# A change to a kernel

A Trainium2 kernel in Tile. Each change is traced through the code before it is run; then its result is given, and at the end why.

## The inputs

From the reference program:

~~~python
kernel_name = 'mk_decoder_preln_d2_seqx_r4_78df49'
~~~

The reference program's inputs, by name, type and shape:

~~~text
x: float32 [8, 256, 512]
ctx_2048: float32 [8, 256, 512]
mask_BxS2_ik0: int32 [8, 256]
L0_attn_w_qkv: float32 [1536, 512]
L0_attn_w_out: float32 [512, 512]
L0_attn_w_c1: float32 [128, 512]
L0_attn_w_c2: float32 [1, 128]
L0_xattn_Wq: float32 [512, 512]
L0_xattn_bq: float32 [512]
L0_xattn_Wk: float32 [512, 512]
L0_xattn_bk: float32 [512]
L0_xattn_Wv: float32 [512, 512]
L0_xattn_bv: float32 [512]
L0_xattn_Wo: float32 [512, 512]
L0_xattn_bo: float32 [512]
L0_xattn_ln_gamma: float32 [512]
L0_xattn_ln_beta: float32 [512]
L0_xattn_residual_scale: float32 []
L0_ffn_gate_weight: float32 [64, 512]
L0_ffn_Wg: float32 [64, 352, 512]
L0_ffn_Wu: float32 [64, 352, 512]
L0_ffn_Wd: float32 [64, 512, 352]
L0_ffn_Sg: float32 [704, 512]
L0_ffn_Su: float32 [704, 512]
L0_ffn_Sd: float32 [512, 704]
L1_attn_in_proj_w: float32 [1284, 512]
L1_attn_conv_w: float32 [768, 4]
L1_attn_conv_b: float32 [768]
L1_attn_dt_bias: float32 [4]
L1_attn_A_log: float32 [4]
L1_attn_D: float32 [4]
L1_attn_norm_w: float32 [512]
L1_attn_out_proj_w: float32 [512, 512]
L1_xattn_gamma: float32 []
L1_ffn_Wr: float32 [512, 8]
L1_ffn_br: float32 [8]
L1_ffn_W1: float32 [512, 2048]
L1_ffn_b1: float32 [2048]
L1_ffn_W2: float32 [2048, 512]
L1_ffn_b2: float32 [512]
L1_ffn_A1: float32 [8, 16, 512]
L1_ffn_B1: float32 [8, 2048, 16]
L1_ffn_A2: float32 [8, 16, 2048]
L1_ffn_B2: float32 [8, 512, 16]
~~~

## The kernel

This version passes the check below. Parts that the changes do not touch are left out, as marked.

~~~python
from contextlib import ExitStack
import numpy as np
import concourse.bass as bass
from concourse import mybir
F32 = mybir.dt.float32
I32 = mybir.dt.int32
U32 = mybir.dt.uint32
U8 = mybir.dt.uint8
BF16 = mybir.dt.bfloat16
AF = mybir.ActivationFunctionType
ALU = mybir.AluOpType
AX = mybir.AxisListType
PSUM = bass.MemoryType.PSUM
DRAM = bass.MemoryType.DRAM
P = 128
B, S, D = 8, 256, 512
T = B * S
NT = T // P
HC = D // P
LN_EPS = 1e-5
HD = 32
SCALE = HD**-0.5
NEG = -1e30
E0, M0, CAP, TOPK, NG, TG = 64, 352, 192, 6, 8, 3
MS, MB = 704, 118
EXPERT_BLOCKS = ((0, 128), (128, 112), (240, 112))
NSLOT = E0 * CAP
NSC = NSLOT // P
BAD = 16384
NH1, NST = 4, 128
E1, F1, R1 = 8, 2048, 16
LORA = 2.0
CONST_W = {
# ... lines 34 to 37 left out
NORM_W = {"sel": 56, "spread": HC * P}
COL_W = {"bq": 4, "bk": 4, "conv_b": 6, "conv_w": 24, "norm_w": 4, "b1": 16, "end": 1}
ROW_W = {
# ... lines 41 to 43 left out
SMALL_W = {"gate": HC * E0, "wr": HC * E1, "wdt": HC * NH1}
FFN_W = {"a1": HC * P, "b2l": D}
def offsets(widths):
    at, out = 0, {}
    for name, w in widths.items():
        out[name] = (at, at + w)
        at += w
    return out
class Decoder:
    def __init__(self, ctx, tc, a, out):
        self.tc, self.nc, self.a, self.out = tc, tc.nc, a, out
        self.cpool = ctx.enter_context(tc.tile_pool(name="const", bufs=1))
        self.xpool = ctx.enter_context(tc.tile_pool(name="x", bufs=1))
        self.wpool = ctx.enter_context(tc.tile_pool(name="w", bufs=8))
        self.dram = ctx.enter_context(tc.tile_pool(name="dram", bufs=1, space=DRAM))
    def pool(self, name, bufs=2):
        return self.tc.tile_pool(name=name, bufs=bufs, reuse_waits="tile")
    def psum(self, name):
        return self.tc.tile_pool(name=name, bufs=1, space=PSUM, reuse_waits="tile")
    def bank(self, tag):
        return self.ps.tile([P, 512], F32, tag=tag, name=tag, bufs=4 if tag == "sc" else 2)
    def weight(self, src, n, w, rows=P):
        t = self.wpool.tile([P, 2048], F32, tag="w", name="w")
        v = t[:rows, : n * w].rearrange("p (n w) -> p n w", n=n)
        self.nc.sync.dma_start(v, src)
        return v
    def pin(self, ins):
        return self.tc.keep_in_program_order(ins)
    def mm(self, out, lhs, rhs, start=True, stop=True):
        self.pin(self.nc.tensor.matmul(out, lhs, rhs, start=start, stop=stop))
    def load_constants(self):
        nc, a = self.nc, self.a
        c = self.cpool.tile([P, sum(CONST_W.values())], F32, name="c_const")
# ... lines 77 to 80 left out
        for i in range(NT):
            t = self.xpool.tile([P, D], F32, name=f"x{i}")
            nc.sync.dma_start(t, a["x"][i * P : (i + 1) * P, :])
            self.x.append(t)
        c = self.cpool.tile([P, sum(COL_W.values())], F32, name="c_cols")
        nc.sync.dma_start(c, a["cols"])
        self.col = {k: c[:, lo:hi] for k, (lo, hi) in offsets(COL_W).items()}
        c = self.cpool.tile([P, sum(ROW_W.values())], F32, name="c_rows")
        nc.sync.dma_start(c, a["rows"].partition_broadcast(P))
        self.row = {k: c[:, lo:hi] for k, (lo, hi) in offsets(ROW_W).items()}
        c = self.cpool.tile([P, sum(SMALL_W.values())], F32, name="c_small")
        nc.sync.dma_start(c, a["small"])
        self.small = {k: c[:, lo:hi] for k, (lo, hi) in offsets(SMALL_W).items()}
        self.nhalf = self.cpool.tile([P, 16], F32, name="c_nhalf")
        nc.vector.memset(self.nhalf, -0.5)
    def stage_constants(self, pool, name, widths):
        c = pool.tile([P, sum(widths.values())], F32, name=name)
        self.nc.sync.dma_start(c, self.a[name])
        return {k: c[:, lo:hi] for k, (lo, hi) in offsets(widths).items()}
    def rsqrt(self, pool, v, eps, tag):
        nc = self.nc
        n = v.shape[1]
        e = pool.tile([P, n], F32, tag=tag + "e", name=tag + "e")
        nc.vector.tensor_scalar(e, v, eps, None, ALU.add)
        r = pool.tile([P, n], F32, tag=tag + "r", name=tag + "r")
        nc.gpsimd.tensor_tensor(r, e, self.nhalf[:, :n], ALU.pow)
        return r
    def layernorm(self, pool, src, dst=None):
        nc = self.nc
        st = pool.tile([P, 6], F32, tag="ln_st", name="ln_st")
        nc.vector.bn_stats(st, src)
        mv = pool.tile([P, 2], F32, tag="ln_mv", name="ln_mv")
        nc.vector.bn_aggr(mv, st)
        r = self.rsqrt(pool, mv[:, 1:2], LN_EPS, "ln")
        if dst is None:
            dst = pool.tile([P, D], F32, tag="xn", name="xn", bufs=3)
        nc.vector.tensor_scalar(dst, src, mv[:, 0:1], r, ALU.subtract, ALU.mult)
        return dst
    def transpose(self, src, dst, n=HC):
        nc = self.nc
        t = self.bank("pt")
        for c in range(n):
            nc.tensor.transpose(t[:, c * P : (c + 1) * P], src[:, c * P : (c + 1) * P], self.ident)
        nc.any.tensor_copy(dst, t[:, : n * P].rearrange("p (c t) -> p c t", c=n))
    def project(self, out, lhs, rhs, n=HC):
        for c in range(n):
            self.nc.tensor.matmul(out, lhs(c), rhs(c), start=c == 0, stop=c == n - 1)
    def nan_clean(self, pool, src, tag, late=False, bufs=2):
        nc = self.nc
        shape = list(src.shape)
        fin = pool.tile(shape, U8, tag="fin", name="fin")
        nc.vector.tensor_scalar(fin, src, 0.0, 0.0, ALU.mult, ALU.is_equal)
        pos = pool.tile(shape, F32, tag="pos", name="pos", bufs=1)
        nc.gpsimd.tensor_scalar(pos, src, 0.0, 1e4, ALU.max, ALU.min)
        got = pool.tile(shape, F32, tag=tag, name=tag, bufs=bufs)
        nc.vector.tensor_scalar(got, src, 0.0, -1e4, ALU.min, ALU.max)
        (nc.gpsimd if late else nc.vector).tensor_tensor(got, got, pos, ALU.add)
        nc.vector.copy_predicated(got, fin, src)
        return got
    def diag(self, pool, r, n, tag="dg"):
        d = pool.tile([P, n, P], F32, tag=tag, name=tag, bufs=3)
        self.nc.gpsimd.tensor_tensor(
            d,
            self.ident.unsqueeze(1).to_broadcast([P, n, P]),
            r.unsqueeze(2).to_broadcast([P, n, P]),
            ALU.mult,
        )
        return d
    def l0_attention(self):
        nc, a = self.nc, self.a
        LEAD = 10
        W = 3 * P // 2
# ... lines 153 to 156 left out
        wo = self.weight(a["wout0"].rearrange("(c p) o -> p c o", p=P), HC, D)
        head = lambda j: slice(j * HD, (j + 1) * HD)
        half = lambda h: slice(h * S, (h + 1) * S)
        pairs = [i ^ 1 for i in range(32)]
        with ExitStack() as ctx:
# ... lines 162 to 164 left out
            bank = lambda: ps.tile([P, D], F32, tag="mm", name="mm", bufs=2)
            identb = one.tile([P, P], BF16, name="identb")
            nc.vector.tensor_copy(identb, self.ident)
            minus = one.tile([P, HC, P], BF16, name="minus")
# ... lines 169 to 171 left out
            at = self.stage_constants(one, "norm", NORM_W)
            sel, spread = at["sel"], at["spread"]
            made = {b: {} for b in range(B)}
            def product(terms):
                for n, (out, lhs, rhs) in enumerate(terms):
                    self.mm(out, lhs, rhs, start=n == 0, stop=n == len(terms) - 1)
            def open_mm(out, lhs, rhs, start, stop):
                self.pin(nc.tensor.matmul(out, lhs, rhs, start=start, stop=stop, skip_group_check=True))
            def normal(b):
                made[b]["xn"] = [self.layernorm(pool, self.x[2 * b + i]) for i in range(2)]
            def turn(b):
                xnT = pool.tile([P, HC, S], F32, tag="xnT", name="xnT")
                for i, xn in enumerate(made[b]["xn"]):
                    t = bank()
                    for c in range(HC):
                        blk = slice(c * P, (c + 1) * P)
                        self.pin(nc.tensor.transpose(t[:, blk], xn[:, blk], self.ident))
                    nc.scalar.copy(xnT[:, :, i * P : (i + 1) * P], t.rearrange("p (c t) -> p c t", c=HC))
                made[b]["xnT"] = xnT
            def features(b, name, o):
# ... lines 192 to 201 left out
                got = pool.tile([P, D], F32, tag=f"{name}{o}", name=f"{name}{o}", bufs=3)
                nc.scalar.copy(got, t)
                turned = pool.tile([P, D], F32, tag="turned", name="turned")
# ... lines 205 to 209 left out
            def values(b, i):
                t = bank()
                product([(t, made[b]["xnT"][:, c, i * P : (i + 1) * P], wv[:, c, :]) for c in range(HC)])
                v = made[b][f"v{i}"] = pool.tile([P, D], F32, tag=f"v{i}", name=f"v{i}", bufs=3)
                nc.scalar.copy(v, t)
            def step(n):
# ... lines 216 to 218 left out
                if b1 < B:
                    g, h = divmod(s1, 2)
                    q, k, o = made[b1][f"q{g // 2}"], made[b1][f"k{g // 2}"], g % 2 * S
                    sc = ps.tile([P, 2, D], F32, tag="s", name="s")
# ... lines 223 to 225 left out
                if 0 <= n and b2 < B:
# ... lines 227 to 229 left out
                    st = ps.tile([P, 2, D], F32, tag="st", name="st")
# ... lines 231 to 236 left out
                if b1 < B:
                    if s1 == 0:
                        made[b1]["m"] = pool.tile([P, 2, 4, HC], F32, tag="m", name="m", bufs=6)
                    g, h = divmod(s1, 2)
                    for j in (2 * h, 2 * h + 1):
                        for i, (lo, hi) in enumerate(((0, P), (P, P + W))):
                            seen = pool.tile([P, W], F32, tag="seen", name="seen")
# ... lines 244 to 249 left out
                if 0 <= n and b2 < B:
# ... lines 251 to 256 left out
                    if h == 1:
                        made[b2][g] = pool.tile([P, 4, W + P], F32, tag="e", name="e", bufs=3)
# ... lines 259 to 261 left out
            def split(b):
                parts = pool.tile([P, 2, P], BF16, tag="parts", name="parts")
# ... lines 264 to 266 left out
                for n in range(3):
                    at = cols[:, :, :, n : n + 3 * HC : 3]
                    nc.vector.tensor_copy(at, m)
                    if n < 2:
                        rest = pool.tile([P, 2, 4, HC], F32, tag="m", name="m", bufs=6)
# ... lines 272 to 274 left out
            def turn_maxima(b):
                t = ps.tile([P, 2 * D], BF16, tag="mm", name="mt", bufs=2)
                for i in range(2):
                    self.pin(nc.tensor.transpose(t[:, i * P : (i + 1) * P], made[b]["parts"][:, i, :], identb))
                mT = made[b]["mT"] = pool.tile([P, S], BF16, tag="mT", name="mT")
                nc.scalar.copy(mT, t[:, :S])
            def outputs(b, g, which):
                w = made[b]
                e = w[g]
                if which == "acc":
                    if g % 2 == 0:
                        w["acc"] = ps.tile([P, D], F32, tag="acc", name="acc")
                    first, o, lhs = g % 2 == 0, g % 2 * S, lambda i, j: w[f"v{i}"][:, (4 * g + j) * HD : (4 * g + j + 1) * HD]
                else:
                    if g == 0:
                        w["sums"] = ps.tile([P, S], F32, tag="sums", name="sums")
# ... lines 291 to 297 left out
                if which == "acc" and g % 2 == 1:
                    w[f"o{g // 2}"] = o = pool.tile([P, D], F32, tag=f"o{g // 2}", name=f"o{g // 2}")
                    nc.scalar.copy(o, w["acc"])
                if which == "sums" and g == 3:
                    w["r"] = r = pool.tile([P, S], F32, tag="r", name="r")
                    nc.vector.reciprocal(r, w["sums"])
            def divide(b, o):
                w = made[b]
                t = bank()
                for h in range(2):
                    g = 2 * o + h
                    self.mm(t[:, half(h)], spread[:, g * P : (g + 1) * P], w["r"])
                nc.vector.tensor_tensor(w[f"o{o}"], w[f"o{o}"], t, ALU.mult)
            def result(b, i):
                w = made[b]
                t = bank()
                product([
                    (t, w[f"o{c // 2}"][:, c % 2 * S + i * P : c % 2 * S + (i + 1) * P], wo[:, c, :])
                    for c in range(HC)
                ])
                x = self.x[2 * b + i]
                nc.vector.tensor_tensor(x, x, t, ALU.add)
# ... lines 320 to 329 left out
            for n in range(-16, 8 * B + 18):
                if n >= -LEAD:
                    step(n)
                for lag, which in ((2, "acc"), (3, "sums")):
                    p = n - lag
                    if p >= 0 and p < 8 * B and p % 2 == 1:
                        outputs(p // 8, p % 8 // 2, which)
                for d, work in between[n % 8]:
                    if 0 <= n // 8 + d < B:
                        work(n // 8 + d)
    def l0_cross(self, front):
# ... lines 341 to 344 left out
        LO, HI = float(np.exp(np.float32(-50.0))), float(np.exp(np.float32(50.0)))
        head = lambda j: slice(j * HD, (j + 1) * HD)
        half = lambda h: slice(h * S, (h + 1) * S)
        with ExitStack() as ctx:
            one = ctx.enter_context(self.pool("b0c", 1))
            pool = ctx.enter_context(self.pool("b0"))
            ps = ctx.enter_context(self.psum("b0p"))
            bank = lambda: ps.tile([P, D], F32, tag="mm", name="mm", bufs=2)
            res = one.tile([P, 1], F32, name="res")
            nc.vector.tensor_scalar(res, self.row["res"], 0.0, 0.3, ALU.max, ALU.min)
            mi = one.tile([P, 2 * B], I32, name="mi")
            nc.sync.dma_start(mi, a["maskT"])
            upper = one.tile([P, 2 * B], F32, name="upper")
            nc.vector.tensor_copy(upper, mi)
            nc.vector.tensor_scalar(upper, upper, 0.5, HI, ALU.is_gt, ALU.mult)
            nc.vector.tensor_scalar(upper, upper, LO, None, ALU.max)
            at = self.stage_constants(one, "norm", NORM_W)
            sel, spread = at["sel"], at["spread"]
            made = {b: {} for b in range(B)}
            moe = front(one, pool, bank)
            def product(terms):
                for n, (out, lhs, rhs) in enumerate(terms):
                    self.mm(out, lhs, rhs, start=n == 0, stop=n == len(terms) - 1)
            def context(b):
                made[b]["ct"] = []
                for c in range(HC // 2):
                    t = pool.tile([P, 2 * S], F32, tag="raw", name="raw")
                    nc.sync.dma_start(
                        t.rearrange("p (c t) -> p c t", c=2),
                        a["ctxT"][2 * c * P : 2 * (c + 1) * P, half(b)].rearrange("(c p) t -> p c t", p=P),
                    )
                    made[b]["ct"].append(self.nan_clean(pool, t, f"ct{c}", True, 1))
            def normal(b):
                made[b]["xn"] = [pool.tile([P, D], F32, tag="xn", name="xn", bufs=3) for _ in range(2)]
                for i, xn in enumerate(made[b]["xn"]):
                    self.layernorm(pool, self.x[2 * b + i], xn)
            def turn(b):
                xnT = pool.tile([P, HC, S], F32, tag="xnT", name="xnT", bufs=1)
                for i, xn in enumerate(made[b]["xn"]):
                    t = bank()
                    for c in range(HC):
                        blk = slice(c * P, (c + 1) * P)
                        self.pin(nc.tensor.transpose(t[:, blk], xn[:, blk], self.ident))
                    nc.scalar.copy(xnT[:, :, i * P : (i + 1) * P], t.rearrange("p (c t) -> p c t", c=HC))
                made[b]["xnT"] = xnT
            def features(b, name, o):
                w, bias = (wq, "bq") if name == "q" else (wk, "bk")
                t = bank()
                raw = pool.tile([P, 2 * S], F32, tag="raw", name="raw")
                for h in range(2):
                    n = 2 * o + h
                    if name == "q":
                        src = [made[b]["xnT"][:, c, :] for c in range(HC)]
                    else:
                        src = [made[b]["ct"][c // 2][:, half(c % 2)] for c in range(HC)]
                    product([(t[:, half(h)], w[:, c, n * P : (n + 1) * P], src[c]) for c in range(HC)])
                for h in range(2):
                    n = 2 * o + h
                    nc.scalar.activation(
                        raw[:, half(h)], t[:, half(h)], AF.Identity, bias=self.col[bias][:, n : n + 1]
                    )
                made[b][f"{name}{o}"] = self.nan_clean(pool, raw, f"{name}{o}", True)
            def values(b, i):
                t = bank()
                ct = made[b]["ct"]
                product([
                    (t, ct[c // 2][:, c % 2 * S + i * P : c % 2 * S + (i + 1) * P], wv[:, c, :])
                    for c in range(HC)
                ])
                raw = pool.tile([P, D], F32, tag="raw", name="raw")
                nc.vector.tensor_tensor(raw, t, self.row["bv"], ALU.add)
                made[b][f"v{i}"] = self.nan_clean(pool, raw, f"v{i}", True)
            def scores(b, s):
                g, kc = divmod(s, 2)
                w, o = made[b], g % 2 * S
                q, k = w[f"q{g // 2}"], w[f"k{g // 2}"]
                if kc == 0:
                    w["st"] = ps.tile([P, 4, 2, S], F32, tag="st", name="st")
                st = w["st"]
                for j in range(4):
                    self.mm(st[:, j, kc, :], k[head(j), o + kc * P : o + (kc + 1) * P], q[head(j), o : o + S])
                e = pool.tile([P, 4, S], F32, tag="e", name="e", bufs=3)
                nc.scalar.activation(e, st[:, :, kc, :], AF.Exp, scale=SCALE)
                low = pool.tile([P, 4, S], F32, tag="low", name="low", bufs=1)
                nc.vector.tensor_scalar(low, e, 1.0, LO, ALU.min, ALU.max)
                nc.vector.scalar_tensor_tensor(e, e, 1.0, low, ALU.max, ALU.mult)
                nc.vector.tensor_scalar(e, e, upper[:, 2 * b + kc : 2 * b + kc + 1], None, ALU.min)
                w[s] = e
            def outputs(b, s):
                g, kc = divmod(s, 2)
                w = made[b]
                e = w.pop(s)
                if s % 4 == 0:
                    w["acc"] = ps.tile([P, D], F32, tag="acc", name="acc")
                if s == 0:
                    w["sums"] = ps.tile([P, S], F32, tag="sums", name="sums")
                for j in range(4):
                    h = slice((4 * g + j) * HD, (4 * g + j + 1) * HD)
                    self.mm(w["acc"][head(j), half(g % 2)], w[f"v{kc}"][:, h], e[:, j, :], kc == 0, kc == 1)
                for j in range(4):
                    self.mm(w["sums"][head(j), :], sel[:, 24 - 8 * g : 56 - 8 * g], e[:, j, :], s == 0, s == 7)
                if s % 4 == 3:
                    w[f"o{g // 2}"] = o = pool.tile([P, D], F32, tag=f"o{g // 2}", name=f"o{g // 2}", bufs=2 - g // 2)
                    nc.scalar.copy(o, w["acc"])
                if s == 7:
                    w["r"] = r = pool.tile([P, S], F32, tag="r", name="r", bufs=1)
                    nc.scalar.copy(r, w["sums"])
                    nc.vector.scalar_tensor_tensor(r, r, 1e-8, r, ALU.mult, ALU.add)
                    nc.vector.reciprocal(r, r)
            def divide(b, o):
                w = made[b]
                t = bank()
                for h in range(2):
                    g = 2 * o + h
                    self.mm(t[:, half(h)], spread[:, g * P : (g + 1) * P], w["r"])
                nc.vector.tensor_tensor(w[f"o{o}"], w[f"o{o}"], t, ALU.mult)
            def result(b, i):
# ... lines 462 to 467 left out
                raw = pool.tile([P, D], F32, tag="raw", name="raw")
                nc.vector.tensor_tensor(raw, t, self.row["bo"], ALU.add)
                d = self.nan_clean(pool, raw, "d")
                mu = pool.tile([P, 1], F32, tag="mu", name="mu")
                nc.scalar.activation(d, d, AF.Copy, scale=res, accum_out=mu)
                nc.vector.tensor_scalar(mu, mu, -1.0 / D, None, ALU.mult)
                nc.scalar.activation(d, d, AF.Identity, bias=mu)
                var = pool.tile([P, 1], F32, tag="var", name="var")
                nc.scalar.activation(raw, d, AF.Square, accum_out=var)
                nc.vector.tensor_scalar(var, var, 1.0 / D, None, ALU.mult)
                r = self.rsqrt(pool, var, LN_EPS, "ln")
                nc.scalar.activation(d, d, AF.Copy, scale=r)
                nc.gpsimd.tensor_tensor(d, d, self.row["ln_g"], ALU.mult)
                nc.gpsimd.tensor_tensor(d, d, self.row["ln_b"], ALU.add)
                x = self.x[2 * b + i]
                nc.gpsimd.tensor_tensor(x, x, d, ALU.add)
            context(0)
            normal(0)
# ... lines 486 to 518 left out
    def l0_moe(self, outer):
        nc, a = self.nc, self.a
        xn_d = self.dram.tile([T, D], F32, name="xn_d")
        y_d = self.dram.tile([NSLOT, D], F32, name="y_d")
        keep = outer.enter_context(self.pool("c0k", 1))
        topw = keep.tile([P, NT, 8], F32, name="topw")
        read = keep.tile([P, TOPK, NT], I32, name="read")
        slots = keep.tile([P, NSC], I32, name="slots")
# ... lines 527 to 530 left out
        def combine(pool, b):
            for i in (2 * b, 2 * b + 1):
                for k in range(TOPK):
                    y = pool.tile([P, D], F32, tag="ye", name="ye", bufs=6)
                    nc.gpsimd.indirect_dma_start(
                        y, None, y_d, bass.IndirectOffsetOnAxis(ap=read[:, k, i : i + 1], axis=0)
                    )
                    nc.vector.scalar_tensor_tensor(
                        self.x[i], y, topw[:, i, k : k + 1], self.x[i], ALU.mult, ALU.add
                    )
        return combine
    def l0_front(self, one, pool, bank, xn_d, topw, read, slots):
# ... lines 543 to 546 left out
        for n, name in (("g", "Sg"), ("u", "Su")):
            for c in range(2):
                t = self.wpool.tile([P, 2048], F32, tag="w", name="w")
# ... lines 550 to 555 left out
        for m in range(4, n_m):
            sd.append(one.tile([P, D], F32, name=f"sd{m}")[: rows(m), :])
            nc.sync.dma_start(sd[m], a["Sd"][m * MB : m * MB + rows(m), :])
        maps = [self.dram.tile([NSLOT, 1], I32, name=f"map{k}_d") for k in range(2)]
        by_lane = lambda m: m.rearrange("(p i) o -> p (i o)", p=P)
        zero = one.tile([P, NSC], I32, name="zero")
# ... lines 562 to 564 left out
        tok = one.tile([P, NT], I32, name="tok")
        nc.gpsimd.iota(tok, [[P, NT]], base=0, channel_multiplier=1)
        token = one.tile([P, NT], F32, name="token")
        nc.vector.tensor_copy(token, tok)
        nc.vector.tensor_scalar(token, token, 1.0, None, ALU.add)
        cum = one.tile([P, E0], F32, name="cum")
        nc.vector.memset(cum, 0.0)
        late = one.tile([P, E0], F32, name="late")
        nc.vector.memset(late, 0.0)
        work = {}
        def normal(b):
            work[b] = {"xn": [self.layernorm(pool, self.x[2 * b + i]) for i in range(2)]}
            for i, xn in enumerate(work[b]["xn"]):
                nc.sync.dma_start(xn_d[(2 * b + i) * P : (2 * b + i + 1) * P, :], xn)
        def turn(b):
            xnT = work[b]["xnT"] = pool.tile([P, HC, S], F32, tag="mT", name="mT", bufs=1)
            for i, xn in enumerate(work[b]["xn"]):
                t = bank()
                for c in range(HC):
                    blk = slice(c * P, (c + 1) * P)
                    self.pin(nc.tensor.transpose(t[:, blk], xn[:, blk], self.ident))
                nc.scalar.copy(xnT[:, :, i * P : (i + 1) * P], t.rearrange("p (c t) -> p c t", c=HC))
        def route(b):
            w = work[b]
            gate = self.small["gate"].rearrange("p (c e) -> p c e", c=HC)
            t = bank()
            lo = t[:, : 2 * E0].rearrange("p (i e) -> p i e", i=2)
            for i in range(2):
                for c in range(HC):
                    self.mm(lo[:, i, :], w["xnT"][:, c, i * P : (i + 1) * P], gate[:, c, :], c == 0, c == HC - 1)
            w["topi"] = topi = pool.tile([P, 2, 8], F32, tag="topi", name="topi")
            w["sel"] = self.l0_choose(pool, lo, topw[:, 2 * b : 2 * b + 2, :], topi)
        def slot(b):
            w = work[b]
            t = bank()
            pos = pool.tile([P, 2, E0], F32, tag="pos_e", name="pos_e", bufs=1)
# ... lines 601 to 608 left out
            past = pool.tile([P, 2, E0], F32, tag="past", name="past", bufs=1)
# ... lines 610 to 615 left out
            hit = pool.tile([P, 4, S], F32, tag="low", name="hit", bufs=1)
# ... lines 617 to 622 left out
            both = pool.tile([P, 2, TOPK], F32, tag="both", name="both")
            nc.vector.tensor_reduce(both, hit, AX.X, ALU.add)
            code = pool.tile([P, 2, TOPK], I32, tag="code", name="code")
# ... lines 626 to 636 left out
        def lanes(code, shape, tag, n=P):
            new = lambda name: pool.tile(shape, I32, tag=tag + name, name=tag + name)[:n]
            lane, col, write, far = (new(name) for name in ("lane", "col", "write", "far"))
            nc.vector.tensor_scalar(lane, code, P - 1, None, ALU.bitwise_and)
            nc.vector.tensor_scalar(col, code, 7, P - 1, ALU.logical_shift_right, ALU.bitwise_and)
            nc.vector.scalar_tensor_tensor(write, lane, float(NSC), col, ALU.mult, ALU.add)
            nc.vector.tensor_scalar(far, code, BAD, None, ALU.bitwise_and)
            nc.vector.tensor_tensor(write, write, far, ALU.add)
            return write
        def last():
# ... lines 647 to 649 left out
            who = pool.tile([P, 1], F32, tag="who", name="who")
            nc.vector.tensor_reduce(who[:E0], t[:E0, P : 2 * P], AX.X, ALU.max)
            nc.vector.tensor_scalar(who[:E0], who[:E0], -1.0, None, ALU.add)
            tok = pool.tile([P, 1], I32, tag="whoi", name="whoi")
            nc.vector.tensor_copy(tok[:E0], who[:E0])
            at = pool.tile([P, 1], F32, tag="at", name="at")
            nc.vector.tensor_scalar(at[:E0], t[:E0, :1], float(CAP), float(BAD), ALU.is_lt, ALU.mult)
            nc.vector.tensor_scalar(at[:E0], at[:E0], self.col["end"][:E0], None, ALU.add)
            code = pool.tile([P, 1], I32, tag="whoc", name="whoc")
# ... lines 659 to 664 left out
            parts = [pool.tile([P, NSC], I32, tag=f"part{k}", name=f"part{k}", bufs=1) for k in range(2)]
# ... lines 666 to 668 left out
        def hidden(b, m):
            w = work[b]
            if m == 0:
                w["hT"] = pool.tile([P, n_m, S], F32, tag="hT", name="hT", bufs=1)
# ... lines 673 to 680 left out
            act = pool.tile([P, S], F32, tag="act", name="act")
            nc.scalar.activation(act[:n], t[:n, :S], AF.Silu)
            nc.vector.tensor_tensor(w["hT"][:n, m, :], act[:n], t[:n, S:], ALU.mult)
        def down(b, i):
            t = bank()
            for m in range(n_m):
                self.mm(t, work[b]["hT"][: rows(m), m, i * P : (i + 1) * P], sd[m], m == 0, m == n_m - 1)
            x = self.x[2 * b + i]
            nc.vector.tensor_tensor(x, x, t, ALU.add)
# ... lines 690 to 693 left out
    def softmax(self, pool, logits, n, tag):
        nc = self.nc
        m = pool.tile([P, 1], F32, tag=tag + "m", name=tag + "m")
        nc.vector.tensor_reduce(m, logits, AX.X, ALU.max, negate=True)
        e = pool.tile([P, n], F32, tag=tag + "x", name=tag + "x")
        s = pool.tile([P, 1], F32, tag=tag + "s", name=tag + "s")
        nc.scalar.activation(e, logits, AF.Exp, bias=m, accum_out=s)
        r = pool.tile([P, 1], F32, tag=tag + "r", name=tag + "r")
        nc.vector.reciprocal(r, s)
        nc.vector.tensor_scalar(e, e, r, None, ALU.mult)
        return e
    def l0_choose(self, pool, logits, topw, topi):
# ... lines 706 to 708 left out
        new = lambda tag, w, dt=F32: pool.tile([P, 2, w], dt, tag=tag, name=tag, bufs=1)
# ... lines 710 to 741 left out
        sel = new("sel", E0)
# ... lines 743 to 746 left out
    def l0_experts(self, pool, xn_d, slots, y_d):
        nc, a = self.nc, self.a
        state = {}
        def gather(pair, n):
            w = state.setdefault(pair, {})
            if n == 0:
                w["xgT"] = pool.tile([P, HC, 2 * CAP], F32, tag="xgT", name="xgT")
            xg = pool.tile([P, D], F32, tag="xg", name="xg", bufs=6)
            i = 3 * pair + n
            nc.gpsimd.indirect_dma_start(
                xg, None, xn_d, bass.IndirectOffsetOnAxis(ap=slots[:, i : i + 1], axis=0)
            )
            w[n] = xg
        def turn(pair, n):
            w = state[pair]
            t = self.bank("pt")
            for c in range(HC):
                blk = slice(c * P, (c + 1) * P)
                self.pin(nc.tensor.transpose(t[:, blk], w[n][:, blk], self.ident))
            nc.any.tensor_copy(w["xgT"][:, :, n * P : (n + 1) * P], t.rearrange("p (c t) -> p c t", c=HC))
        def load(pair, h):
            e = 2 * pair + h
            w = state[pair]
            w["g", h] = self.weight(a["Wg"][e].rearrange("p (c m) -> p c m", c=HC), HC, M0)
            w["u", h] = self.weight(a["Wu"][e].rearrange("p (c m) -> p c m", c=HC), HC, M0)
            t = self.wpool.tile([P, 2048], F32, tag="w", name="w")
            wd = w["d", h] = t[:, : 3 * D].rearrange("p (n w) -> p n w", n=3)
            nc.sync.dma_start(wd[:, 0, :], a["Wd"][e, :P, :])
            nc.sync.dma_start(wd[:112, 1:, :], a["Wd"][e, P:, :].rearrange("(c p) o -> p c o", p=112))
            w["a", h] = pool.tile([P, 3, CAP], F32, tag="aT", name="aT", bufs=4)
        def hidden(pair, h, m):
# ... lines 778 to 786 left out
            act = pool.tile([P, CAP], F32, tag="act", name="act", bufs=3)
            nc.scalar.activation(act[:n_m], ps[:n_m, :CAP], AF.Silu)
            nc.vector.tensor_tensor(w["a", h][:n_m, m, :], act[:n_m], ps[:n_m, S : S + CAP], ALU.mult)
        def first(pair, h):
            w = state[pair]
            ps = self.bank("mm")
            for m, (_, n_m) in enumerate(EXPERT_BLOCKS):
                self.mm(ps, w["a", h][:n_m, m, :P], w["d", h][:n_m, m, :], m == 0, m == 2)
            e = 2 * pair + h
            y = pool.tile([P, D], F32, tag="yo", name="yo", bufs=4)
            nc.any.tensor_copy(y, ps)
            nc.sync.dma_start(y_d[e * CAP : e * CAP + P, :], y)
        def last(pair):
# ... lines 800 to 807 left out
            y = pool.tile([P, D], F32, tag="yo", name="yo", bufs=4)
# ... lines 809 to 816 left out
        late = []
# ... lines 818 to 835 left out
    def l1_mamba(self, combine):
# ... lines 837 to 846 left out
        with ExitStack() as ctx:
# ... lines 848 to 850 left out
            bank = lambda tag: ps.tile([P, D], F32, tag=tag, name=tag, bufs=4 if tag == "sc" else 2)
            ea = one.tile([P, NH1], F32, name="ea")
            nc.scalar.activation(ea, self.row["A_log"], AF.Exp)
            made = {b: {} for b in range(B)}
            def product(terms):
                for n, (out, lhs, rhs) in enumerate(terms):
                    self.mm(out, lhs, rhs, start=n == 0, stop=n == len(terms) - 1)
            def normal(b):
                made[b]["xn"] = [self.layernorm(pool, self.x[2 * b + i]) for i in range(2)]
            def turn(b):
                xnT = made[b]["xnT"] = pool.tile([P, HC, S], F32, tag="xnT", name="xnT")
                for i, xn in enumerate(made[b]["xn"]):
                    t = bank("pt")
                    for c in range(HC):
                        blk = slice(c * P, (c + 1) * P)
                        self.pin(nc.tensor.transpose(t[:, blk], xn[:, blk], self.ident))
                    nc.scalar.copy(xnT[:, :, i * P : (i + 1) * P], t.rearrange("p (c t) -> p c t", c=HC))
            def convolve(b, o):
                w = made[b]
                if o == 0:
                    w["xbc"] = pool.tile([P, 6, S], F32, tag="xbc", name="xbc")
                    w["cin"] = pool.tile([P, 6, S + 3], F32, tag="cin", name="cin")
# ... lines 873 to 882 left out
                for h in range(2):
                    n = 2 * o + h
                    tap = lambda k: self.col["conv_w"][:, 4 * n + k : 4 * n + k + 1]
                    acc = pool.tile([P, S], F32, tag="acc", name="acc", bufs=3)
# ... lines 887 to 892 left out
            def gate(b, i):
                w = made[b]
                t = bank("mm")
                product([(t, w["xnT"][:, c, i * P : (i + 1) * P], wz[:, c, :]) for c in range(HC)])
                z = w["z", i] = pool.tile([P, D], F32, tag=f"z{i}", name=f"z{i}")
                nc.scalar.activation(z, t, AF.Silu)
            def steps(b):
# ... lines 900 to 907 left out
                w["dA"] = pool.tile([P, 2, NH1], F32, tag="dA", name="dA")
# ... lines 909 to 911 left out
            def begin(b, i):
                w = made[b]
                tok = slice(i * P, (i + 1) * P)
                xb = pool.tile([P, 2, P], F32, tag="xb", name="xb")
# ... lines 916 to 920 left out
                tri = pool.tile(wide, F32, tag="tri", name="tri", bufs=1)
# ... lines 922 to 926 left out
                mT = pool.tile(wide, F32, tag="mT", name="mT")
                nc.vector.tensor_tensor(mT, heads(gram), each(self.le), ALU.mult)
                L = pool.tile(wide, F32, tag="L", name="L", bufs=1)
                nc.scalar.activation(L, heads(seg), AF.Exp)
                xdt = pool.tile(wide, F32, tag="xdt", name="xdt")
                nc.gpsimd.tensor_tensor(xdt, each(xb[:, 0, :]), across(w["dt"][:, i, :]), ALU.mult)
                nc.gpsimd.tensor_tensor(mT, mT, L, ALU.mult)
                y = pool.tile(wide, F32, tag="y", name="y")
                nc.gpsimd.tensor_tensor(y, each(xb[:, 0, :]), across(self.row["D"]), ALU.mult)
                pc = bank("pt")
                self.mm(pc[:, :NH1], self.le if i else self.gt, dA)
                dec = pool.tile([P, NH1], F32, tag="dec", name="dec")
                nc.scalar.activation(dec, pc[:, :NH1], AF.Exp)
                if i == 0:
                    left = pool.tile(wide, F32, tag="left", name="left", bufs=1)
# ... lines 942 to 944 left out
            def scan(b, i):
# ... lines 946 to 948 left out
                if i == 0:
                    pst = bank("sc")
                    self.mm(pst, w["bs"], w["left"].rearrange("p h n -> p (h n)"))
                    w["state"] = pool.tile(wide, F32, tag="state", name="state", bufs=1)
# ... lines 953 to 957 left out
                if i == 1:
# ... lines 959 to 961 left out
                    off = pool.tile(wide, F32, tag="off", name="off", bufs=1)
# ... lines 963 to 965 left out
                ms = pool.tile([P, NH1], F32, tag="ms", name="ms")
                sq = pool.tile([P, P], F32, tag="sq", name="sq")
# ... lines 968 to 971 left out
            def scale(b, i):
                y = made[b]["chunk", i][2]
                nc.vector.tensor_tensor(y, y, across(made[b]["gn", i]), ALU.mult)
            def flip(b, i):
                w = made[b]
                y = w["chunk", i][2]
                t = bank("pt")
                for h in range(NH1):
                    self.pin(nc.tensor.transpose(t[:, h * P : (h + 1) * P], y[:, h, :], self.ident))
                yT = w["yT", i] = pool.tile(wide, F32, tag="yT", name="yT")
                nc.vector.tensor_tensor(yT, heads(t), across(self.col["norm_w"]), ALU.mult)
            def result(b, i):
                yT = made[b]["yT", i]
                t = bank("mm")
                product([(t, yT[:, c, :], wo[:, c, :]) for c in range(HC)])
                x = self.x[2 * b + i]
                nc.vector.tensor_tensor(x, x, t, ALU.add)
# ... lines 989 to 998 left out
    def softplus(self, pool, ps):
        nc = self.nc
        t = lambda tag: pool.tile([P, 2, NH1], F32, tag=tag, name=tag)
# ... lines 1002 to 1017 left out
    def l1_cross(self):
        nc, a = self.nc, self.a
        LEAD = 12
        with ExitStack() as ctx:
# ... lines 1022 to 1024 left out
            identb = one.tile([P, P], BF16, name="identb")
            nc.vector.tensor_copy(identb, self.ident)
            minus = one.tile([P, P], BF16, name="minus")
# ... lines 1028 to 1032 left out
            def begin(u):
                b, i = divmod(u, 2)
                if i == 0:
                    vTs[b] = pool.tile([P, HC, S], F32, tag="vT", name="vT", bufs=3)
# ... lines 1037 to 1039 left out
                k = pool.tile([P, D], F32, tag="k", name="k", bufs=4)
                nc.sync.dma_start(k, a["ctx"][b * S + i * P : b * S + (i + 1) * P, :])
                q = pool.tile([P, D], F32, tag="q", name="q", bufs=4)
                self.layernorm(pool, self.x[2 * b + i], q)
                m = pool.tile([P, HC, 4], F32, tag="m", name="m", bufs=6)
                unit[u] = dict(q=q, k=k, m=m, e={})
            def first(g):
                w, c, h = unit[g // 8], g % 8 // 2, g % 2
                got = []
                for j in (2 * h, 2 * h + 1):
                    sc = ps.tile([P, D], F32, tag="s", name="s", bufs=3)
                    self.mm(sc, w["q"][head(j), c * P : (c + 1) * P], w["k"][head(j), :])
                    got.append((w["m"][:, c, j : j + 1], sc))
                return got
            def split(u):
                parts = pool.tile([P, HC, P], BF16, tag="parts", name="parts")
                nc.gpsimd.memset(parts, 0.0)
                cols = parts.rearrange("p c (j s) -> p c j s", j=4)
                m = unit[u]["m"]
                for n in range(3):
                    nc.vector.tensor_copy(cols[:, :, :, n], m)
                    if n < 2:
                        rest = pool.tile([P, HC, 4], F32, tag="m", name="m", bufs=6)
                        nc.vector.tensor_tensor(rest, m, cols[:, :, :, n], ALU.subtract)
                        m = rest
                unit[u]["parts"] = parts
            def turn(u):
                t = ps.tile([P, 2 * D], BF16, tag="s", name="mt", bufs=3)
                for c in range(HC):
                    self.pin(nc.tensor.transpose(t[:, c * P : (c + 1) * P], unit[u]["parts"][:, c, :], identb))
                mT = pool.tile([P, D], BF16, tag="mT", name="mT")
                nc.scalar.copy(mT, t[:, :D])
                unit[u]["mT"] = mT
            def second(t):
                w, kc, h = unit[t // 8], t % 8 // 2, 1 - t % 2
                if h == 1:
                    w["e"][kc] = pool.tile([P, 4, D], F32, tag="e", name="e", bufs=3)
                got = []
                for j in (2 * h, 2 * h + 1):
                    st = ps.tile([P, D], F32, tag="st", name="st", bufs=3)
# ... lines 1080 to 1085 left out
            def outputs(u, kc, which):
                w = unit[u]
                b, i = divmod(u, 2)
                if kc == 0:
                    w[which] = ps.tile([P, D if which == "acc" else P], F32, tag=which, name=which)
# ... lines 1091 to 1102 left out
            def end(u):
                w = unit.pop(u)
                acc = pool.tile([P, D], F32, tag="o", name="o")
                nc.scalar.activation(acc, w["acc"], AF.Copy, scale=self.row["gamma"])
                r = pool.tile([P, P], F32, tag="r", name="r")
                nc.vector.reciprocal(r, w["sums"])
                ending[u] = acc, r
            def quotient(u):
                acc, r = ending.pop(u)
                t = ps.tile([P, D], F32, tag="s", name="rb", bufs=3)
                for c in range(HC):
                    blk = slice(c * P, (c + 1) * P)
                    self.mm(t[:, blk], spread[:, blk], r)
                rb = pool.tile([P, D], F32, tag="rb", name="rb")
                nc.scalar.copy(rb, t)
                nc.gpsimd.tensor_tensor(acc, acc, rb, ALU.mult)
                nc.gpsimd.tensor_tensor(self.x[u], self.x[u], acc, ALU.add)
# ... lines 1120 to 1144 left out
    def l1_ffn(self):
        nc, a = self.nc, self.a
        NF = F1 // P
        G = 2 * P
# ... lines 1149 to 1153 left out
        with ExitStack() as ctx:
            one = ctx.enter_context(self.pool("f0c", 1))
            pool = ctx.enter_context(self.pool("f0"))
            b1 = one.tile([P, F1], F32, name="b1l")
            nc.sync.dma_start(b1, a["B1"])
            a2 = one.tile([P, NF, P], F32, name="a2l")
# ... lines 1160 to 1162 left out
            b2 = one.tile([P, D], F32, name="b2")
            nc.sync.dma_start(b2, a["b2"].partition_broadcast(P))
            for g in range(T // G):
                xnT = pool.tile([P, HC, G], F32, tag="xnT", name="xnT")
                hot = [pool.tile([P, G], F32, tag=f"hot{k}", name=f"hot{k}") for k in range(2)]
                wts = [pool.tile([P, G], F32, tag=f"wts{k}", name=f"wts{k}") for k in range(2)]
                wsum = pool.tile([P, 2], F32, tag="wsum", name="wsum")
# ... lines 1170 to 1177 left out
                for k in range(2):
                    t = pool.tile([P, G], F32, tag=f"t1{k}", name=f"t1{k}")
                    nc.vector.scalar_tensor_tensor(t, ps[:, :G], LORA, hot[k], ALU.mult, ALU.mult)
                    t1.append(t)
                mix = pool.tile([P, NF, G], F32, tag="mix", name="mix", bufs=1)
                pt2 = [self.bank("pt") for _ in range(2)]
                for f in range(NF):
# ... lines 1185 to 1187 left out
                    base = pool.tile([P, G], F32, tag="base", name="base")
                    nc.any.tensor_copy(base, ps[:, :G])
                    got = []
                    for k in range(2):
                        ps = self.bank("sc")
                        nc.tensor.matmul(ps[:, :G], b1[:, cols], t1[k], start=True, stop=True)
                        h = pool.tile([P, G], F32, tag=f"h{k}", name=f"h{k}")
# ... lines 1195 to 1201 left out
                for k in range(2):
                    t = pool.tile([P, G], F32, tag=f"t2{k}", name=f"t2{k}", bufs=1)
# ... lines 1204 to 1218 left out
    def l1_route(self, pool, xnT, hot, wts, wsum, tok):
        nc = self.nc
        wr = self.small["wr"].rearrange("p (c e) -> p c e", c=HC)
        ps = self.bank("mm")
        self.project(ps[:, :E1], lambda c: xnT[:, c, :], lambda c: wr[:, c, :])
        lg = pool.tile([P, E1], F32, tag="lg", name="lg")
        nc.vector.tensor_tensor(lg, ps[:, :E1], self.row["br"], ALU.add)
        probs = self.softmax(pool, lg, E1, "r1")
        top = pool.tile([P, 8], F32, tag="top", name="top")
        nc.vector.max(top, probs)
        ti = pool.tile([P, 8], U32, tag="ti", name="ti")
        nc.vector.max_index(ti, top, probs)
        tf = pool.tile([P, 8], F32, tag="tf", name="tf")
        nc.vector.tensor_copy(tf, ti)
        nc.vector.tensor_tensor(wsum, top[:, 0:1], top[:, 1:2], ALU.add)
        for k in range(2):
            oh = pool.tile([P, E1, R1], F32, tag="oh", name="oh")
# ... lines 1236 to 1246 left out
def decode(tc, a, out):
    with ExitStack() as ctx:
        d = Decoder(ctx, tc, a, out)
        d.load_constants()
        with ExitStack() as late:
            d.l0_attention()
            combine = d.l0_moe(late)
            d.l1_mamba(combine)
        d.l1_cross()
        with d.psum("ps2") as d.ps:
            d.l1_ffn()
# ... lines 1258 to 1321 left out
def kernel(**inputs):
# ... lines 1323 to 1328 left out
    for name, v in given.items():
        arrays[f"in_{name}"] = v
        aps[name] = nc.dram_tensor(f"in_{name}", v.shape, mybir.dt.from_np(v.dtype), kind="ExternalInput").ap()
    out = nc.dram_tensor("out", (T, D), F32, kind="ExternalOutput").ap()
# ... lines 1333 to 1337 left out
~~~

## The check

Each version is built for the chip and then run in the instruction-level simulator with its race detector on. The run must end, and the outputs must be finite and agree with the reference within bounds. A version can fail by a data race, a semaphore race, a deadlock, NaN or inf, wrong values, a read of memory that it has not written, or a refusal by the build. The simulator fills memory that was never written with NaN and refuses most reads of bytes that still belong to an earlier tile. Tile gives a tile its slot at its first write; tiles of one tag take their slots in the order in which the code first writes them, while other ready work may be reordered; a deadlock over slots is found when the kernel is built.

## Change 1, to the kernel above

~~~diff
--- before.py
+++ after.py
@@ -93,6 +93,9 @@
         self.small = {k: c[:, lo:hi] for k, (lo, hi) in offsets(SMALL_W).items()}
         self.nhalf = self.cpool.tile([P, 16], F32, name="c_nhalf")
         nc.vector.memset(self.nhalf, -0.5)
+        self.low = self.cpool.tile([P, 1], F32, name="c_low")
+        nc.vector.memset(self.low, -3e38)
+        nc.vector.tensor_scalar(self.low, self.low, 10.0, None, ALU.mult)
     def stage_constants(self, pool, name, widths):
         c = pool.tile([P, sum(widths.values())], F32, name=name)
         self.nc.sync.dma_start(c, self.a[name])
@@ -125,16 +128,14 @@
     def project(self, out, lhs, rhs, n=HC):
         for c in range(n):
             self.nc.tensor.matmul(out, lhs(c), rhs(c), start=c == 0, stop=c == n - 1)
-    def nan_clean(self, pool, src, tag, late=False, bufs=2):
+    def nan_clean(self, pool, src, tag, bufs=2):
         nc = self.nc
         shape = list(src.shape)
         fin = pool.tile(shape, U8, tag="fin", name="fin")
         nc.vector.tensor_scalar(fin, src, 0.0, 0.0, ALU.mult, ALU.is_equal)
-        pos = pool.tile(shape, F32, tag="pos", name="pos", bufs=1)
-        nc.gpsimd.tensor_scalar(pos, src, 0.0, 1e4, ALU.max, ALU.min)
         got = pool.tile(shape, F32, tag=tag, name=tag, bufs=bufs)
-        nc.vector.tensor_scalar(got, src, 0.0, -1e4, ALU.min, ALU.max)
-        (nc.gpsimd if late else nc.vector).tensor_tensor(got, got, pos, ALU.add)
+        nc.vector.tensor_scalar(got, src, -1e4, 1e4, ALU.max, ALU.min)
+        nc.vector.scalar_tensor_tensor(got, src, self.low, got, ALU.is_ge, ALU.mult)
         nc.vector.copy_predicated(got, fin, src)
         return got
     def diag(self, pool, r, n, tag="dg"):
@@ -349,7 +350,7 @@
             one = ctx.enter_context(self.pool("b0c", 1))
             pool = ctx.enter_context(self.pool("b0"))
             ps = ctx.enter_context(self.psum("b0p"))
-            bank = lambda: ps.tile([P, D], F32, tag="mm", name="mm", bufs=2)
+            bank = lambda: ps.tile([P, D], F32, tag="mm", name="mm", bufs=3)
             res = one.tile([P, 1], F32, name="res")
             nc.vector.tensor_scalar(res, self.row["res"], 0.0, 0.3, ALU.max, ALU.min)
             mi = one.tile([P, 2 * B], I32, name="mi")
@@ -373,7 +374,7 @@
                         t.rearrange("p (c t) -> p c t", c=2),
                         a["ctxT"][2 * c * P : 2 * (c + 1) * P, half(b)].rearrange("(c p) t -> p c t", p=P),
                     )
-                    made[b]["ct"].append(self.nan_clean(pool, t, f"ct{c}", True, 1))
+                    made[b]["ct"].append(self.nan_clean(pool, t, f"ct{c}", 1))
             def normal(b):
                 made[b]["xn"] = [pool.tile([P, D], F32, tag="xn", name="xn", bufs=3) for _ in range(2)]
                 for i, xn in enumerate(made[b]["xn"]):
@@ -403,7 +404,7 @@
                     nc.scalar.activation(
                         raw[:, half(h)], t[:, half(h)], AF.Identity, bias=self.col[bias][:, n : n + 1]
                     )
-                made[b][f"{name}{o}"] = self.nan_clean(pool, raw, f"{name}{o}", True)
+                made[b][f"{name}{o}"] = self.nan_clean(pool, raw, f"{name}{o}")
             def values(b, i):
                 t = bank()
                 ct = made[b]["ct"]
@@ -413,7 +414,7 @@
                 ])
                 raw = pool.tile([P, D], F32, tag="raw", name="raw")
                 nc.vector.tensor_tensor(raw, t, self.row["bv"], ALU.add)
-                made[b][f"v{i}"] = self.nan_clean(pool, raw, f"v{i}", True)
+                made[b][f"v{i}"] = self.nan_clean(pool, raw, f"v{i}")
             def scores(b, s):
                 g, kc = divmod(s, 2)
                 w, o = made[b], g % 2 * S
@@ -434,21 +435,29 @@
                 g, kc = divmod(s, 2)
                 w = made[b]
                 e = w.pop(s)
-                if s % 4 == 0:
+                if kc == 0:
                     w["acc"] = ps.tile([P, D], F32, tag="acc", name="acc")
-                if s == 0:
-                    w["sums"] = ps.tile([P, S], F32, tag="sums", name="sums")
-                for j in range(4):
-                    h = slice((4 * g + j) * HD, (4 * g + j + 1) * HD)
-                    self.mm(w["acc"][head(j), half(g % 2)], w[f"v{kc}"][:, h], e[:, j, :], kc == 0, kc == 1)
-                for j in range(4):
-                    self.mm(w["sums"][head(j), :], sel[:, 24 - 8 * g : 56 - 8 * g], e[:, j, :], s == 0, s == 7)
-                if s % 4 == 3:
-                    w[f"o{g // 2}"] = o = pool.tile([P, D], F32, tag=f"o{g // 2}", name=f"o{g // 2}", bufs=2 - g // 2)
-                    nc.scalar.copy(o, w["acc"])
+                acc = w["acc"]
+                for n, lhs in enumerate((
+                    lambda j: w[f"v{kc}"][:, (4 * g + j) * HD : (4 * g + j + 1) * HD],
+                    lambda j: sel[:, 24 - 8 * g : 56 - 8 * g],
+                )):
+                    for j in range(4):
+                        self.pin(nc.tensor.matmul(
+                            acc[head(j), half(n)], lhs(j), e[:, j, :], start=kc == 0 and n == 0, stop=kc == 1,
+                            skip_group_check=True,
+                        ))
+                if kc == 1:
+                    if g % 2 == 0:
+                        w[f"o{g // 2}"] = pool.tile([P, D], F32, tag=f"o{g // 2}", name=f"o{g // 2}", bufs=2 - g // 2)
+                    nc.scalar.copy(w[f"o{g // 2}"][:, half(g % 2)], acc[:, :S])
+                    if g == 0:
+                        w["r"] = pool.tile([P, S], F32, tag="r", name="r")
+                        nc.scalar.copy(w["r"], acc[:, S:])
+                    else:
+                        nc.vector.tensor_tensor(w["r"], w["r"], acc[:, S:], ALU.add)
                 if s == 7:
-                    w["r"] = r = pool.tile([P, S], F32, tag="r", name="r", bufs=1)
-                    nc.scalar.copy(r, w["sums"])
+                    r = w["r"]
                     nc.vector.scalar_tensor_tensor(r, r, 1e-8, r, ALU.mult, ALU.add)
                     nc.vector.reciprocal(r, r)
             def divide(b, o):
~~~

### Trace

1. The hunks, in order.
 - `load_constants`: adds `self.low`, a [P, 1] F32 tile in the const pool, written by a memset of -3e38 and then multiplied by 10 in place.
 - `nan_clean`: drops `late`, the tag `pos` and both gpsimd-capable operations. It now clamps on the vector engine, multiplies by a comparison with `self.low`, then does the unchanged predicated copy.
 - `l0_cross` `bank`: PSUM tag `mm` goes from 2 to 3 slots.
 - `context`, `features`, `values`: the call sites lose `True`.
 - `outputs`: PSUM tag `sums` goes. One `acc` tile is taken per g instead of per two g; columns 0:256 hold outputs and 256:512 hold sums. `o0`/`o1` are written in halves, and `r` is summed on the vector engine with the pool's default slot count.

2. `self.low`: the memset writes all 128 partitions, then `nc.vector.tensor_scalar(self.low, self.low, 10.0, None, ALU.mult)` reads and overwrites them. -3e38 is inside fp32 range; the product -3e39 is outside, so the value is -inf. Every reader names this tile after both writes, and Tile tracks the read after write, so the bytes exist before use. Does the -inf itself break anything? It is only a comparison operand: `src >= -inf` gives 1 or 0. It is never added or multiplied into data, so no inf reaches an output through it. Whether an intermediate inf is refused on sight is not shown by any printed line; some risk remains there.

3. `nan_clean` values, with the operand order fixed by the existing `scalar_tensor_tensor(e, e, 1.0, low, ALU.max, ALU.mult)`: out, in0, scalar, in1.
 - The new line is (src >= low) * got.
 - Finite src 5: got = 5, times 1 is 5, and then `copy_predicated` writes 5.
 - Src 20000: got = 1e4, then `fin` is 1 and src is restored, as before.
 - +inf: got = 1e4, times 1. -inf: got = -1e4, and -inf >= -inf is true, so -1e4. Both match the old sum of the two clamps.
 - NaN: the comparison is 0. The old form gave 0 only if max with NaN returns the other operand; under that rule got is -1e4 and the product is -0.0, equal to zero. Values agree.

4. Legality of that line. `src` is SBUF at all the printed call sites (`t`, `raw`), `got` is SBUF, and both start at partition 0. The [P, 1] scalar is also at partition 0. The Trainium skill's VectorE page makes different start quadrants of two SBUF inputs the hazard; here they are equal. Output over in1 uses the identical pattern, element for element, and a two-tensor operation has no mode that splits one tensor over both ports. `self.low` is passed whole as a [P, 1] scalar, in the form that `layernorm` uses for `r`. Closed.

5. Call sites. `nan_clean(pool, t, f"ct{c}", 1)` now binds bufs=1, what the fifth argument gave before. `features` and `values` get bufs=2, the default as before. `result` passes only the tag "d". No printed call still passes `late`.

6. PSUM space. `st` is [P, 4, 2, 256] F32 = 8192 bytes = 4 banks. `acc` is 2048 bytes = 1 bank. `mm` is 3 banks. Total 8 of 8. Before: 4 + 1 + 1 (`sums`) + 2 = 8. The removed bank pays for the new one, and `front` uses the same `bank`.

7. SBUF space. `pos` at one slot of 2 KiB leaves; `r` gains one slot of 1 KiB. `c_low` adds one small padded tile in the const pool. Net growth in this phase is negative.

8. Accumulation in one bank. Trip s = 0 (g 0, kc 0): for n = 0, j = 0..3, `start` is true and the outputs go to partitions 32j..32j+31, columns 0:256. The PSUM page says such a matmul clears the bits of the whole 2 KiB bank on the quadrants written. Here each j owns exactly one quadrant, so j = 1 does not disturb j = 0. Then n = 1 with `start` false writes columns 256:512, whose bits are clear, so it overwrites.

9. Trip s = 1 (kc 1): all eight have `start` false. Columns 0:256 have set bits, columns 256:512 have set bits, and both add. Could a sums matmul move before its quadrant's clear? Each is wrapped in `self.pin`, which keeps program order, and the TensorE page says matmuls start and complete in program order. At s = 2 a new `acc` tile starts and clears again. The last trip, s = 7, is g 3, kc 1, the same as s = 1. K is 128 throughout, so no two row tiles write one bank.

10. Sums. Formerly one bank gathered s = 0..7 with `sel[:, 24 - 8 * g : 56 - 8 * g]`. Now each g forms its kc 0 + kc 1 part: g = 0 is copied to `r`, and g = 1, 2, 3 are added by `tensor_tensor(w["r"], w["r"], acc[:, S:], ALU.add)`. This is the same total over eight trips. That add has one PSUM input, which is legal. The 1e-8 step and reciprocal run after the g = 3 add, under `if s == 7`.

11. Same-bank readers. For g >= 1, ScalarE copies `acc[:, :S]` while VectorE adds `acc[:, S:]`. Different columns of one bank and quadrant still collide by the PSUM page. Both are accesses of one Tile tensor, and Tile serializes any same-bank pair of two engines within a tensor. The question is closed by that ordering.

12. Halves of `o`. s = 1 allocates `o0` and writes columns 0:256; s = 3 writes 256:512 of the same object. s = 5 and s = 7 do so for `o1`. All 512 columns are written before `divide` reads any of them, provided `divide` follows s = 7, which it needs for `r` anyway.

13. Slot timing. `r` of batch b is now first written at s = 1 instead of s = 7, and `divide(b - 1, ...)` may still be reading the old one; two slots cover that. `o0` moves from s = 3 to s = 1 and has two slots. `o1` has one slot and moves from s = 7 to s = 5. If `result(b - 1, 1)` were placed after outputs(b, 6), the s = 5 copy would wait for `o1`, the next `acc` for that copy, and the pinned matmuls of `result` would stand behind it: a deadlock. The placement is in left-out lines of `l0_cross`. The passing version only shows that the old `o1` is free by s = 7. No printed line puts `result` that late, so this stays possible, not found.

14. `acc` reuse at each g: the s = 2 matmuls wait for the copy and the `r` write of s = 1. Those need `o0` and `r` slots, which step 13 covers, so the tighter rotation alone makes only a stall.

15. Weighing. The riskiest access is the sums half written with `start` false in a shared bank; the quadrant-wise clear by the n = 0 matmul closes it. Remaining doubts are the earlier `o1` write against one slot, then the deliberate -inf constant. Neither is shown to fail by a printed line, so the forecast is a pass.

Verdict before the run: it passes the check (chance of passing: 66 in 100).

### Result

The version produced NaN or inf.

~~~text
NonfiniteError: c_low_108 has 128 nonfinite elements, 100%
~~~

## Trying a fix

Step 2 computed this value and left its refusal open: -3e38 times 10 becomes -inf in all 128 rows of `c_low`, the message's 128 elements, 100%. `nan_clean` therefore needs finite constants that still send NaN to zero and -inf to -1e4.

~~~diff
--- before.py
+++ after.py
@@ -94,7 +94,4 @@
         self.nhalf = self.cpool.tile([P, 16], F32, name="c_nhalf")
         nc.vector.memset(self.nhalf, -0.5)
-        self.low = self.cpool.tile([P, 1], F32, name="c_low")
-        nc.vector.memset(self.low, -3e38)
-        nc.vector.tensor_scalar(self.low, self.low, 10.0, None, ALU.mult)
     def stage_constants(self, pool, name, widths):
         c = pool.tile([P, sum(widths.values())], F32, name=name)
@@ -135,6 +132,7 @@
         nc.vector.tensor_scalar(fin, src, 0.0, 0.0, ALU.mult, ALU.is_equal)
         got = pool.tile(shape, F32, tag=tag, name=tag, bufs=bufs)
-        nc.vector.tensor_scalar(got, src, -1e4, 1e4, ALU.max, ALU.min)
-        nc.vector.scalar_tensor_tensor(got, src, self.low, got, ALU.is_ge, ALU.mult)
+        nc.vector.tensor_scalar(got, src, 0.0, -1e4, ALU.min, ALU.max)
+        nc.vector.scalar_tensor_tensor(got, src, 0.0, got, ALU.max, ALU.add)
+        nc.vector.tensor_scalar(got, got, 1e4, None, ALU.min)
         nc.vector.copy_predicated(got, fin, src)
         return got
~~~

No infinite constant remains. NaN gives 0 + 0, -inf gives 0 - 1e4, and +inf gives inf + 0, capped at 1e4; finite values are restored by the predicated copy. `pos` stays removed and no tile is added. A +inf source would put inf in `got` before the cap, but that source would itself be nonfinite. The larger risk is what the early stop hid: the shared accumulation bank. Chance of passing: 74 in 100.

The patched version passed the check.

The run confirms that the finite form passes with `pos` still removed, the early `o1` write and the shared `acc` bank; no chip run was made. It removes the infinite constant without adding order. By the code both forms give the same cleaned values, so the patch satisfies the check and mends nothing that a chip would likely meet. It gives up the two-operation form for a third vector operation per call, and for a +inf source `got` holds inf until the final `min`. That the inputs exercise NaN or infinite sources is not shown.

## Why change 1 failed

The rule that decides the case comes from the check: NaN or inf fails a version, and the message shows that this holds for a constant tile that is never an output. Before the change, `nan_clean` took only finite literals, 0.0, 1e4 and -1e4.

By the code a chip would likely not be harmed, since the -inf is only compared and never enters data. This was not run on a chip.

The trace in hindsight. Step 2 went wrong in its weighing. It computed the value correctly ("-3e39 is outside, so the value is -inf"), then set it aside because "no inf reaches an output through it", and left a refusal on sight as only "some risk".

The check asks that the outputs be finite, but it also lists "NaN or inf" among the failures without limiting it to outputs. The product of the two printed constants makes the inf on every schedule, so it should have been the main doubt before the run.

Step 15 ranked this certain event below the possible slot deadlock of step 13. That deadlock does not occur: the patched version differs from the failing one only in `self.low` and the clamp lines of `nan_clean`, so it keeps the early `o1` write and its single slot, and it built and ran. The bank count of step 6 and the accumulation reasoning of steps 8 to 10 agree with that pass.

To carry over. When a change builds a constant on the chip, multiply its literals out against the dtype's range. Under a check that fails inf on the way, a tile that holds an infinity on purpose fails even if it is only compared.
